# A change to a kernel

A Trainium2 kernel in Tile. Each change is traced through the code before it is run; then its result is given, and at the end why.

## The inputs

The reference program's inputs, by name, type and shape:

~~~text
x: float32 [4, 512, 512]
ctx_1024: float32 [4, 512, 256]
L0_xattn_Wq: float32 [128, 256]
L0_xattn_bq: float32 [128]
L0_xattn_Wk: float32 [128, 256]
L0_xattn_bk: float32 [128]
L0_ffn_ln1_w: float32 [512]
L0_ffn_ln2_w: float32 [512]
L0_ffn_wq: float32 [512, 2048]
L0_ffn_wk: float32 [512, 2048]
L0_ffn_wv: float32 [512, 2048]
L0_ffn_wo: float32 [2048, 512]
L0_ffn_gate_w: float32 [16, 512]
L0_ffn_eg_w: float32 [16, 352, 512]
L0_ffn_eu_w: float32 [16, 352, 512]
L0_ffn_ed_w: float32 [16, 512, 352]
L0_ffn_sg_w: float32 [704, 512]
L0_ffn_su_w: float32 [704, 512]
L0_ffn_sd_w: float32 [512, 704]
~~~

## The kernel

This version passes the check below. Parts that the changes do not touch are left out, as marked.

~~~python
import math
from contextlib import ExitStack
import concourse.bass as bass
import concourse.tile as tile
from concourse import mybir
from concourse.masks import make_identity
from concourse._compat import with_exitstack
F16 = mybir.dt.float16
F32 = mybir.dt.float32
I32 = mybir.dt.int32
U32 = mybir.dt.uint32
AF = mybir.ActivationFunctionType
ALU = mybir.AluOpType
AX = mybir.AxisListType
P = 128
B, S, D = 4, 512, 512
T = B * S
C = D // P
NT = S // P
CC = 256 // P
H, HD = 16, 128
G = 8
HG = H // G
GW = HG * HD
E, K, I = 16, 6, 352
SI = 704
# ... lines 27 to 39 stand in the diff
PS = 4096.0
GS = 8.0
LAG = 1
MLAG = 2
PSC = 1.0 / (HS * WS)
@with_exitstack
def xattn_moe_block_kernel(ctx: ExitStack, tc: tile.TileContext, x, ctxT, wqkx, bqk, ln1, ln2,
                           wqk, wv, wo, gate, ew0, ew1, ed, sgu, sd, out, stop=None):
    nc = tc.nc
    const = ctx.enter_context(tc.tile_pool(name="const", bufs=1))
    hpool = ctx.enter_context(tc.tile_pool(name="hpool", bufs=4))
    dram = ctx.enter_context(tc.tile_pool(name="dram", bufs=1, space=bass.MemoryType.DRAM))
    psum = ctx.enter_context(tc.tile_pool(name="psum", bufs=1, space=bass.MemoryType.PSUM))
    NB = dict(a=3, s=3, w=2)
    def bank(tag, name):
        return psum.tile([P, 512], F32, tag=tag, name=name, bufs=NB[tag])
    pin = tc.keep_in_program_order
    def split(hi, lo, src, scale):
        return (nc.scalar.activation(hi, src, AF.Copy, scale=scale),
                nc.vector.scalar_tensor_tensor(lo, src, scale, hi, ALU.mult, ALU.subtract))
    def split1(hi, lo, src, eng=nc.vector):
        nc.scalar.activation(hi, src, AF.Copy)
        eng.tensor_tensor(lo, src, hi, ALU.subtract)
    def mm3(o, terms, start=True, stop=True, hold=None):
        n = len(terms)
        for j, (lh, ll, rh, rl) in enumerate(terms):
            ins = nc.tensor.matmul(o, lh, rh, start=start and j == 0, stop=False)
            if hold and j == 0:
                after(ins, hold)
            nc.tensor.matmul(o, lh, rl, start=False, stop=False)
            ins = nc.tensor.matmul(o, ll, rh, start=False, stop=stop and j == n - 1)
        return ins
    def flip(o, i):
        return nc.sync.dma_start_transpose(out=o, in_=i)
    def after(ins, first):
        tc.add_manual_dep(ins.ins, first.ins.name,
                          mybir.DependencyInfo(mybir.DependencyClass.NoSync, mybir.DependencyReason.DATA),
                          reason="order on the queue")
    mhalf = const.tile([P, NT], F32, name="mhalf")
    nc.vector.memset(mhalf, -0.5)
    def rsqrt(o, v, eps):
        n = o.shape[1]
        nc.vector.tensor_scalar(o, v, eps, None, ALU.add)
        nc.gpsimd.tensor_tensor(o, o, mhalf[:, :n], ALU.pow)
    ident = const.tile([P, P], F32, name="ident")
    make_identity(nc, ident)
    tri = const.tile([P, P], F32, name="tri")
    nc.gpsimd.memset(tri, 1.0)
    nc.gpsimd.affine_select(out=tri, in_=tri, pattern=[[1, P]], compare_op=ALU.is_gt, fill=0.0,
                            base=0, channel_multiplier=-1)
    causal = const.tile([P, S], F32, name="causal")
    nc.vector.memset(causal, 0.0)
    nc.vector.tensor_scalar(causal[:, S - P:], tri, -1e9, None, ALU.mult)
    su = const.tile([P, P], F16, name="su")
    nc.vector.tensor_copy(su, tri)
    onesm = const.tile([P, P], F16, name="onesm")
    nc.vector.memset(onesm, 1.0)
    ioi = const.tile([P, E], I32, name="ioi")
    nc.gpsimd.iota(ioi, pattern=[[1, E]], base=0, channel_multiplier=0)
    ioe = const.tile([P, E], F32, name="ioe")
    nc.vector.tensor_copy(ioe, ioi)
# ... lines 101 to 120 stand in the diff
    slotu = const.tile([P, B * NT, K], U32, name="slotu")
    macc = const.tile([P, E], F16, name="macc0")
    nc.vector.memset(macc, 0.0)
    scat = []
# ... lines 125 to 131 stand in the diff
    actx = ctx.enter_context(ExitStack())
    ap_ = actx.enter_context(tc.tile_pool(name="ap", bufs=1, side="right", reuse_waits="tile"))
    at_ = actx.enter_context(tc.tile_pool(name="at", bufs=2, side="right", reuse_waits="tile"))
    asm = actx.enter_context(tc.tile_pool(name="asm", bufs=4, side="right", reuse_waits="tile"))
    stg = bpool("stg")
    wp = bpool("wp")
    wg = bpool("wg")
    hq = bpool("hq")
    vp = bpool("vp")
    he = bpool("he")
    ht = bpool("ht")
    bsm = bpool("bsm", 5)
    xp = bpool("xp")
    x2p = bpool("x2p", 1)
# ... lines 146 to 153 left out
    split(wxp[:, 0], wxp[:, 1], wx32, WS)
    bx = ap_.tile([P, 2], F32, name="bx")
    nc.sync.dma_start(bx, bqk)
    ln1b = ap_.tile([P, D], F32, name="ln1b")
    early_st = {}
    def xattn(b):
        ct32 = ctx_load(b) if b else ct0
        xt = (ap_ if b else x2p).tile([P, NT, D], F32, tag="xt" if b else "x2", name=f"xt{b}")
        nc.sync.dma_start(xt, x[b].rearrange("(t p) d -> p t d", p=P))
        if b == 0:
            nc.sync.dma_start(ln1b, ln1.partition_broadcast(P))
            for nm, src in (("wqk0", wqk[0]), ("wv0", wv[0])):
                t = vp.tile([P, NT, 2, GW], F16, tag="vt", name=f"{nm}_st")
                early_st[nm] = t.rearrange("p t a d -> p (t a d)").bitcast(F32)
                nc.sync.dma_start(early_st[nm], src)
        ctp = ap_.tile([P, 2, CC, S], F16, name="ctp")
        for j, ins in enumerate(split(ctp[:, 0], ctp[:, 1], ct32, HS)):
# ... lines 171 to 177 stand in the diff
            n = 1024 if dt is F16 else S
            if b:
                return at_.tile([P, n], dt, tag="h" if dt is F16 else "f", name=nm)
            i = used[nm] = used.get(nm, -1) + 1
            if nm in ("lx", "hd"):
                if i % 2 == 0:
# ... lines 184 to 190 stand in the diff
                    for nm in ("lnp", "ptp"))
        rs = asm.tile([P, NT], F32, name="rs4", bufs=2)
        nb = asm.tile([P, NT], F32, name="nb4", bufs=2)
        def stats():
            mv = asm.tile([P, NT, 2], F32, name="mvs", bufs=2)
            for m in range(NT):
                st = asm.tile([P, 6], F32, name="st")
                ins = nc.vector.bn_stats(st, xt[:, m, :])
                if b == 1 and m == 0:
                    after(ins, zz["hh", 0])
                nc.vector.bn_aggr(mv[:, m, :], st)
            zz["rs", b] = nc.vector.tensor_scalar(rs, mv[:, :, 1], 1e-5, 1.0 / (WS * WS), ALU.add, ALU.mult)
            nc.gpsimd.tensor_tensor(rs, rs, mhalf, ALU.pow)
            nc.vector.scalar_tensor_tensor(nb, mv[:, :, 0], -1.0, rs, ALU.mult, ALU.mult)
        def layer_norm(m):
            lx = tmp("lx", F32)
            nc.gpsimd.tensor_scalar(lx, xt[:, m, :], rs[:, m:m + 1], nb[:, m:m + 1], ALU.mult, ALU.add)
            lh, hi, lo = pair(tmp("lh", F16))
            nc.scalar.activation(hi, xt[:, m, :], AF.Identity, bias=nb[:, m:m + 1], scale=rs[:, m:m + 1])
            (nc.gpsimd if b or m > 1 else nc.vector).tensor_tensor(lo, lx, hi, ALU.subtract)
            flip(lnp[:, :, m * P:(m + 1) * P], lh)
# ... lines 212 to 216 left out
        for a in range(2):
            ps = bank("a", f"xq{b}_{a}")
            w0 = [a * CC * P + c * P for c in range(CC)]
            mm3(ps, [(wxp[:, 0, w0[c]:w0[c] + P], wxp[:, 1, w0[c]:w0[c] + P],
                      ctp[:, 0, c, :], ctp[:, 1, c, :]) for c in range(CC)],
                hold=zz["xm", 0, 3] if b == 1 and a >= 1 else None)
            t = ap_.tile([P, 2, S], F16, name=f"xqk{a}", bufs=2)
            qf = tmp("qf", F32)
            ins = nc.vector.tensor_scalar(qf, ps, PSC, bx[:, a:a + 1], ALU.mult, ALU.add)
            if b == 0:
                after(ins, zz["rs", 0])
            split1(t[:, 0], t[:, 1], qf)
            qk.append(t)
        if b == 0:
            after(nc.vector.tensor_scalar(ln1b, ln1b, HS, None, ALU.mult), zz["rs", 0])
        yield
        for m in range(NT):
            ml = slice(m * P, (m + 1) * P)
            if b:
# ... lines 236 to 238 left out
                yield
            ps = bank("s", f"en{b}_{m}")
            mm3(ps, [(qk[0][:, 0, ml], qk[0][:, 1, ml], qk[1][:, 0], qk[1][:, 1])])
            nm = asm.tile([P, 1], F32, name="nm")
            ins = nc.vector.tensor_reduce(nm, ps, AX.X, ALU.max, negate=True)
# ... lines 244 to 247 left out
            nc.scalar.activation(pm, ps, AF.Exp, bias=nm, accum_out=sm)
# ... lines 249 to 251 left out
            pn, hi, lo = pair(tmp("pn", F16))
            zz["sm", b] = split(hi, lo, pm, rc)
            zz["ptp", b] = flip(ptp[:, :, ml], pn)
            yield
        hT[b] = hpool.tile([P, 2 * C, S], F16, tag="hT", name=f"hT{b}")
        for t in range(NT):
            ps = bank("w", f"xm{b}_{t}")
            tl = slice(t * P, (t + 1) * P)
            xv = xt[:, t, :]
            zz["xm", b, t] = mm3(ps, [(lnp[:, c, tl], lnp[:, C + c, tl], ptp[:, c], ptp[:, C + c]) for c in range(C)])
            nc.vector.scalar_tensor_tensor(xv, ps, 1.0 / (WS * PS), xv, ALU.mult, ALU.add)
# ... lines 263 to 273 left out
            nc.vector.scalar_tensor_tensor(hu, xv, mv[:, 0:1], ln1b, ALU.subtract, ALU.mult)
            yield
# ... lines 276 to 282 left out
            yield
            hh, hi, lo = pair(tmp("hh", F16))
            zz["hh", b] = split(hi, lo, hu, r2[:, 1:2])[1]
            zz["hT", b] = flip(hT[b][:, :, tl], hh)
            yield
    if stop == "A":
        for b in range(B):
            for _ in xattn(b):
                pass
        return
    bg = [xattn(b) for b in range(B)]
    def step(b, n=1):
        for _ in range(n):
            next(bg[b], None)
    step(0, 99)
# ... lines 298 to 310 stand in the diff
    gtf = gtp.rearrange("p a c e -> p a (c e)")
    for j, ins in enumerate(split(gtf[:, 0], gtf[:, 1], g32, WS)):
        after(ins, zz["sm", 0][j])
    step(1, 1 + 2 * NT)
    shx = {}
    def shared_pool():
        actx.close()
        sp = ctx.enter_context(tc.tile_pool(name="sp", bufs=1, side="right", reuse_waits="tile"))
        shx["p"] = ctx.enter_context(tc.tile_pool(name="ac0", bufs=1, side="right", reuse_waits="tile"))
        shw = shx["w"] = sp.tile([P, 2, C * 2 * SI], F16, name="shw")
        sdw = shx["d"] = sp.tile([P, 2, 6 * D], F16, name="sdw")
        for j in range(0, C * 2 * SI, 1024):
            pieces.append((shw[:, :, j:min(j + 1024, C * 2 * SI)], sgu[:, j:min(j + 1024, C * 2 * SI)]))
        for j in range(0, 6 * D, 1024):
            pieces.append((sdw[:, :, j:j + 1024], sd[:, j:j + 1024]))
    def fetch(b, pool, tag, n, src, scr, nm):
        w = pool.tile([P, 2, n], F16, tag=tag, name=f"{nm}_{b}")
# ... lines 328 to 330 left out
        first = nm in early_st
        if first:
            st_ = early_st[nm]
        else:
            st_ = stg.tile([P, 1024], F32, tag="st", name=f"{nm}_st")
            ins = nc.sync.dma_start(st_[:, :n], src)
            if nm == "wqk1":
                after(ins, zz["hT", 0])
        for j, ins in enumerate(split(w[:, 0], w[:, 1], st_[:, :n], WS)):
            if first:
                after(ins, zz["sm", 0][j])
        ins = (nc.sync if nm == "wqk0" else nc.gpsimd).dma_start(scr, w.rearrange("p a n -> p (a n)"))
        if nm == "wqk0":
            after(ins, zz["ptp", 0])
# ... lines 345 to 347 left out
    def shared_weights():
        if loaded:
            dst, st_ = loaded.pop()
            for ins in split(dst[:, 0], dst[:, 1], st_, WS):
                pin(ins)
            if not pieces:
                nc.vector.tensor_copy(dst[SR:, 0, D:], dst[:SR, 1, D:])
        if pieces:
            dst, src = pieces.pop(0)
            n = src.shape[1]
            st_ = stg.tile([P, 1024], F32, tag="st", name="shst")[:, :n]
            pin(nc.gpsimd.dma_start(st_, src))
            loaded.append((dst, st_))
    def scatter(n):
# ... lines 362 to 374 stand in the diff
            sq = xp.tile([P, D], F16, tag="h2", name="rsq", bufs=1)
            nc.scalar.activation(sq, x2[:, t, :], AF.Square, scale=1.0 / math.sqrt(D),
                                 accum_out=ms[:, t:t + 1])
        rr = bsm.tile([P, NT], F32, name="rrs")
        rsqrt(rr, ms, 1e-6)
        h2T[b] = hpool.tile([P, 2 * C, S], F16, tag="hT", name=f"h2T{b}")
        for t in range(NT):
            tt = b * NT + t
# ... lines 383 to 392 stand in the diff
            nc.gpsimd.tensor_tensor(x1t, x1t, x2[:, t, :], ALU.add)
            nc.gpsimd.dma_start(r_d[b][:, t, :], x1t)
    def route2(b):
        lg = bank("s", f"lg{b}")
        for t in range(NT):
            tl = slice(t * P, (t + 1) * P)
            n = 0
            for c in range(C):
                for a in range(2):
                    for e in range(2):
                        nc.tensor.matmul(lg[:, t * E:(t + 1) * E], h2T[b][:, a * C + c, tl], gtp[:, e, c, :],
                                         start=n == 0, stop=n == 15)
                        n += 1
        bs = slice(b * NT, (b + 1) * NT)
        lgv = lg[:, :NT * E].rearrange("p (t e) -> p t e", e=E)
        mx = rp.tile([P, NT], F32, name="gmx", bufs=1)
        nc.vector.tensor_reduce(mx, lgv, AX.X, ALU.max)
        pr = rp.tile([P, NT, E], F32, name="gpr", bufs=1)
        nc.vector.tensor_tensor(pr, lgv, mx.unsqueeze(2).to_broadcast([P, NT, E]), ALU.subtract)
        nc.scalar.activation(pr, pr, AF.Exp, scale=PSC)
        sm = rp.tile([P, NT], F32, name="gsm", bufs=1)
        nc.vector.tensor_reduce(sm, pr, AX.X, ALU.add)
        rc = rp.tile([P, NT], F32, name="grc", bufs=1)
        nc.vector.reciprocal(rc, sm)
        nc.vector.tensor_tensor(pr, pr, rc.unsqueeze(2).to_broadcast([P, NT, E]), ALU.mult)
        v8 = rp.tile([P, NT, 8], F32, name="v8", bufs=1)
        i8 = rp.tile([P, NT, 8], U32, name="i8", bufs=1)
# ... lines 420 to 422 left out
        sv = rp.tile([P, NT], F32, name="gsv", bufs=1)
        nc.vector.tensor_reduce(sv, v8[:, :, :K], AX.X, ALU.add)
        rv = rp.tile([P, NT], F32, name="grv", bufs=1)
        nc.vector.reciprocal(rv, sv)
        ix = rp.tile([P, NT, K], F32, name="ix", bufs=1)
        nc.vector.tensor_copy(ix, i8[:, :, :K])
        oh = rp.tile([P, NT * K, E], F32, name="oh", bufs=1)
        nc.vector.tensor_tensor(
            oh, ix.rearrange("p t k -> p (t k)").unsqueeze(2).to_broadcast([P, NT * K, E]),
            ioe.unsqueeze(1).to_broadcast([P, NT * K, E]), ALU.is_equal)
        mf = rp.tile([P, NT, E], F32, name="mf", bufs=1)
        nc.vector.tensor_reduce(mf, oh.rearrange("p (t k) e -> p t e k", k=K), AX.X, ALU.add)
        mm = rp.tile([P, NT, E], F16, name="mm", bufs=1)
        nc.vector.tensor_copy(mm, mf)
        cs = mf
        for sft in (1, 2, 4, 8):
            nx = rp.tile([P, NT, E], F32, name="rcs", bufs=2)
            nc.vector.tensor_copy(nx[:, :, :sft], cs[:, :, :sft])
            nc.gpsimd.tensor_tensor(nx[:, :, sft:], cs[:, :, sft:], cs[:, :, :E - sft], ALU.add)
            cs = nx
        nc.gpsimd.tensor_tensor(cs, cs, mf, ALU.mult)
        nc.gpsimd.tensor_tensor(pr, pr, rv.unsqueeze(2).to_broadcast([P, NT, E]), ALU.mult)
        zz[b] = oh, mm, cs, pr
    def route3(b):
        nonlocal macc
        oh, mm, cs, pr = zz[b]
        bs = slice(b * NT, (b + 1) * NT)
        rk = bank("s", f"rk{b}")
# ... lines 451 to 465 left out
        for dst, val in ((slot, rb), (cw, pr)):
# ... lines 467 to 477 left out
    def values(b, g):
# ... lines 479 to 481 left out
        for t2 in range(0, NT, 2):
            if t2:
                yield
            ps = bank("a", f"v{b}_{g}_{t2}").rearrange("p (t d) -> p t d", t=2)
# ... lines 486 to 490 left out
    def queries(b, h):
        hb = hT[b]
        wt = fetch(b, wp, "wqk", 1024, wqk[h], wqk_d[h], f"wqk{h}").rearrange("p l (a c d) -> p l a c d", a=2, c=C)
# ... lines 494 to 502 left out
        for a, ps in enumerate(pss):
# ... lines 504 to 506 left out
    def scores(b, h):
        qk = qks[b, h]
        pt = pts[b, h] = ht.tile([P, 2 * NT, S], F16, tag="pt", name="pt")
        for t in range(NT):
            w = (t + 1) * P
            tl = slice(t * P, w)
            if t == 2:
                ps = low
            else:
                ps = bank("s", f"sc{b}_{h}_{t}")
            if t == 0:
                low, ps = ps[:, P:], ps[:, :P]
# ... lines 519 to 521 left out
            nm = bsm.tile([P, 1], F32, name="bnm")
# ... lines 523 to 529 left out
            pn = he.tile([P, 2 * w], F16, tag=f"pn{t}", name=f"pn{t}")
# ... lines 531 to 545 left out
    def project(b, g):
# ... lines 547 to 551 left out
        for t in range(NT):
            tl = slice(t * P, (t + 1) * P)
            ps = bank("w", f"wo{b}_{g}_{t}")
# ... lines 555 to 560 left out
            accs[b] = pool.tile([P, NT, D], F32, tag="hT", name=f"acc{b}")
            nc.sync.dma_start(accs[b], r_d[b])
        return accs[b]
    SH = S // 2
    def gate_up(b, half, hid, tmp):
        shw = shx["w"]
        cl = slice(half * SH, (half + 1) * SH)
        hs = hid().rearrange("p (i a s) -> p i a s", i=6, a=2)
        for ic in range(6):
            R = P if ic < 5 else SR
            def proj(ps, a):
                o0 = ic * 8 * P + a * C * P
# ... lines 573 to 575 left out
            sg, hf = t[:, :SH], t[:, SH:]
            pg = bank("a", f"sg{b}_{half}_{ic}")[:, :SH]
            proj(pg, 0)
            nc.scalar.activation(sg[:R], pg[:R], AF.Silu, scale=PSC)
            if ic < 5:
                pu = bank("w", f"su{b}_{half}_{ic}")[:, :SH]
# ... lines 582 to 592 left out
    def shared_down(b, half, hs, last=False):
        sdw = shx["d"]
        acc = residual(b)
        for t in range(half * NT // 2, (half + 1) * NT // 2):
            tl = slice(t * P - half * SH, (t + 1) * P - half * SH)
            ps = bank("s", f"sy{b}_{t}")
            mm3(ps, [(hs[:, ic, 0, tl], hs[:, ic, 1, tl],
                      sdw[:, 0, ic * D:(ic + 1) * D], sdw[:, 1, ic * D:(ic + 1) * D]) for ic in range(5)], stop=False)
            nc.tensor.matmul(ps, hs[:, 5, 0, tl], sdw[:, 0, 5 * D:], start=False, stop=False)
            nc.tensor.matmul(ps, hs[:SR, 5, 1, tl], sdw[:SR, 0, 5 * D:], start=False, stop=True)
            nc.vector.scalar_tensor_tensor(acc[:, t], ps, 1.0 / (GS * WS), acc[:, t], ALU.mult, ALU.add)
            if last:
                store(b * NT + t, acc[:, t])
    def early():
        return (lambda: ht.tile([P, 2 * NT, S], F16, tag="pt", name="hs0").rearrange("p k s -> p (k s)")[:, :12 * SH],
                lambda: stg.tile([P, 1024], F32, tag="st", name="sg0")[:, :2 * SH])
    NH = B * H
    for n in range(NH + LAG):
        if n < NH:
            b, h = divmod(n, H)
            if h == 0:
                for j in range(1, b + 1):
                    step(j, 99)
                if b == B - 1:
                    shared_pool()
            parts = [queries(b, h)]
            if h % HG == 0:
                parts.append(values(b, h // HG))
# ... lines 621 to 624 left out
            for p in parts:
                for _ in p:
# ... lines 627 to 634 left out
        if 0 <= m < NH:
# ... lines 636 to 638 left out
                    project(b, 0)
                project(b, h // HG)
            if n == NH:
                hs0.append(gate_up(0, 1, *early()))
            if h == H - 1:
                route1(b, x2s[b])
                if stop == "B":
                    nc.sync.dma_start(out[b].rearrange("(t p) d -> p t d", p=P), x2s[b])
        if m >= H:
            b, h = divmod(m - H, H)
            if h == 3:
                route2(b)
            elif h == 4:
# ... lines 652 to 657 stand in the diff
    if stop == "B":
        return
    for half in range(2):
        shared_down(0, half, hs0[half])
    bctx.close()
    st2 = ctx.enter_context(tc.tile_pool(name="st2", bufs=2, side="right", reuse_waits="tile"))
    def shared_up(b, half):
        return gate_up(b, half, lambda: st2.tile([P, 12 * SH], F16, name="hs"),
                       lambda: st2.tile([P, 2 * SH], F32, name="sgt"))
    def shared(b, half):
        shared_down(b, half, shared_up(b, half))
    route2(B - 1)
    route3(B - 1)
# ... lines 671 to 717 stand in the diff
    mt = ms1.tile([P, E], F32, name="mt")
    nc.vector.tensor_reduce(mt, gt, AX.X, ALU.add)
    cs = mt
    for sft in (1, 2, 4, 8):
        nx = ms1.tile([P, E], F32, name=f"cs{sft}")
        nc.vector.tensor_copy(nx[:, :sft], cs[:, :sft])
        nc.vector.tensor_tensor(nx[:, sft:], cs[:, sft:], cs[:, :E - sft], ALU.add)
        cs = nx
    tot = ms1.tile([1, 1], I32, name="tot")
    nc.vector.tensor_copy(tot, cs[0:1, E - 1:E])
    fl = ms1.tile([P, E], F32, name="fl")
    nc.vector.tensor_scalar(fl, cs, iop, None, ALU.is_le)
    ex = ms1.tile([P, 1], F32, name="ex")
    nc.vector.tensor_reduce(ex, fl, AX.X, ALU.add)
    nc.vector.tensor_tensor(fl, fl, mt, ALU.mult)
    eb = ms1.tile([P, 1], F32, name="eb")
    nc.vector.tensor_reduce(eb, fl, AX.X, ALU.add)
# ... lines 735 to 853 stand in the diff
            acc = residual(tt // NT)[:, tt % NT]
# ... lines 855 to 897 stand in the diff
def host_layout(i):
    import numpy as np
    f = {k: np.asarray(v) for k, v in i.items()}
    g = lambda n: f["L0_ffn_" + n]
    r = {}
    r["x"] = f["x"]
    r["ctxT"] = f["ctx_1024"].transpose(0, 2, 1).reshape(B, CC, P, S).transpose(0, 2, 1, 3)
    r["wqkx"] = np.stack([_pc(f["L0_xattn_Wq"].T, CC), _pc(f["L0_xattn_Wk"].T, CC)], 1)
    r["bqk"] = np.stack([f["L0_xattn_bq"], f["L0_xattn_bk"]], 1)
    r["ln1"] = g("ln1_w")
    r["ln2"] = g("ln2_w")
    r["wqk"] = np.stack([g(n).reshape(C, P, H, HD).transpose(2, 1, 0, 3) for n in ("wq", "wk")], 2)
    r["wv"] = g("wv").reshape(C, P, G, GW).transpose(2, 1, 0, 3)
    r["wo"] = g("wo").reshape(G, HG, P, D).transpose(0, 2, 1, 3)
# ... lines 912 to 919 stand in the diff
    cols = [w[:, :, j * P:(j + 1) * P].reshape(P, C * P) for j in range(5) for w in (sg, su)]
    cols.append(np.concatenate([sg[:, :, 5 * P:], su[:, :, 5 * P:]], 2).reshape(P, C * P))
    r["sgu"] = np.concatenate(cols, 1)
    r["sd"] = _pc(np.pad(g("sd_w").T, ((0, 6 * P - SI), (0, 0))), 6).reshape(P, 6 * D)
    return {k: np.ascontiguousarray(v) for k, v in r.items()}
_OUTS = [((B, S, D), "float32")]
def kernel(**inputs):
    import numpy as _np
    import concourse.bacc as _bacc
    import concourse.tile as _tile
    from concourse import mybir as _mybir
    from concourse.bass_utils import run_bass_kernel_spmd as _run
    nc = _bacc.Bacc("TRN2", target_bir_lowering=False, num_devices=1)
    arrays, args = {}, []
    for name, a in host_layout(inputs).items():
        arrays[f"in_{name}_dram"] = a
        args.append(nc.dram_tensor(f"in_{name}_dram", a.shape, _mybir.dt.from_np(a.dtype), kind="ExternalInput").ap())
    for i, (shape, dtype) in enumerate(_OUTS):
        dt = _mybir.dt.from_np(_np.dtype(dtype))
        args.append(nc.dram_tensor(f"out_{i}_dram", shape, dt, kind="ExternalOutput").ap())
# ... lines 940 to 943 left out
~~~

## The check

Each version is built for the chip and then run in the instruction-level simulator with its race detector on. The run must end, and the outputs must be finite and agree with the reference within bounds. A version can fail by a data race, a semaphore race, a deadlock, NaN or inf, wrong values, a read of memory that it has not written, or a refusal by the build. The simulator fills memory that was never written with NaN and refuses most reads of bytes that still belong to an earlier tile. Tile gives a tile its slot at its first write; tiles of one tag take their slots in the order in which the code first writes them, while other ready work may be reordered; a deadlock over slots is found when the kernel is built. The race detector takes semaphore waits and drains, with what follows from them, as order. Queue order serves between TensorE's matmuls and transposes, except in the row-tile case below; on another engine it does not order a compute instruction's write after an earlier compute instruction's read, whatever the distance. It also counts as data races, when nothing orders them, two engines on one PSUM bank and 32-partition quadrant, reads included; two matmuls from different row tiles of one tiling mode into one bank and quadrant; and two Pool instructions in which different Q7 cores both read or both write the same 16 partitions, the cores being counted from each operand's start partition. A wait on an engine's compute instruction covers its earlier compute instructions. Most reads of SBUF or PSUM bytes last written under another tensor's name are refused, padding included.

## Change 1, to the kernel above

~~~diff
--- before.py
+++ after.py
@@ -27,13 +27,14 @@
 G2 = 2 * I
 IP = 3 * P
 SR = SI - 5 * P
-SCAP = 6
-XN = 8
-ON = 61
 LB = T // P
-NS = E * SCAP
-XB = XN * P + 1
-YX = XB + NS * P
+CAP = 832
+FB = CAP // P
+HB = CAP - FB * P
+CUTS = (0, FB // 2 * P, CAP)
+CW = CAP - CUTS[1]
+ON = 60
+ROWS = E * T + 1
 WS = 256.0
 HS = 16.0
 VS = 64.0
@@ -101,20 +102,20 @@
     kp1 = const.tile([P, K], F32, name="kp1")
     nc.vector.tensor_scalar(kp1, ioe[:, :K], 1.0, None, ALU.add)
     ebase = const.tile([P, E], F32, name="ebase")
-    nc.vector.tensor_scalar(ebase, ioe, float(T), None, ALU.mult)
-    tokid = const.tile([P, B * NT], I32, name="tokid")
-    nc.gpsimd.iota(tokid, pattern=[[P, B * NT]], base=0, channel_multiplier=1)
+    nc.vector.tensor_scalar(ebase, ioe, float(T), 1.0, ALU.mult, ALU.add)
+    iopi = const.tile([P, 1], I32, name="iopi")
+    nc.gpsimd.iota(iopi, pattern=[[0, 1]], base=0, channel_multiplier=1)
     iop = const.tile([P, 1], F32, name="iop")
-    nc.vector.tensor_copy(iop, tokid[:, 0:1])
+    nc.vector.tensor_copy(iop, iopi)
     hid_d = [dram.tile([P, NT, D], F32, name=f"hid_d{b}") for b in range(B)]
     x1_d = [dram.tile([P, NT, D], F32, name=f"x1_d{b}") for b in range(B)]
     wqk_d = [dram.tile([P, 2048], F16, name=f"wqk_d{h}") for h in range(H)]
     wv_d = [dram.tile([P, 8 * GW], F16, name=f"wv_d{g}") for g in range(G)]
     wo_d = [dram.tile([P, 2 * HG * D], F16, name=f"wo_d{g}") for g in range(G)]
-    h2_d = dram.tile([T + 1, 2 * D], F16, name="h2_d")
+    xs_d = dram.tile([ROWS, 2 * D], F16, name="xs_d")
     r_d = [dram.tile([P, NT, D], F32, name=f"r_d{b}") for b in range(B)]
-    l_d = dram.tile([(E * LB + 1) * P, 1], I32, name="l_d")
-    y_d = dram.tile([YX + (ON - XN) * P, D], F32, name="y_d")
+    y_d = dram.tile([E * CAP + 1, D], F32, name="y_d")
+    yo_d = dram.tile([ROWS, D], F32, name="yo_d")
     cw = const.tile([P, B * NT, K], F32, name="cw")
     tid = const.tile([P, B * NT, K], F32, name="tid")
     slot = const.tile([P, B * NT, K], F32, name="slot")
@@ -125,7 +126,9 @@
     zz = {}
     hT = [None] * B
     h2T = [None] * B
-    rp = ctx.enter_context(tc.tile_pool(name="rp", bufs=1))
+    rctx = ctx.enter_context(ExitStack())
+    rp = rctx.enter_context(tc.tile_pool(name="rp", bufs=1, reuse_waits="tile"))
+    h2ps = {}
     bctx = ctx.enter_context(ExitStack())
     def bpool(name, bufs=2):
         return bctx.enter_context(tc.tile_pool(name=name, bufs=bufs, reuse_waits="tile"))
@@ -171,7 +174,7 @@
             if b == 1:
                 after(ins, zz["sm", 0][j])
         spare = dict(pm=[(he, "pe3"), (xp, "h2"), (he, "pe3"), (xp, "x1t")],
-                     lx=[(wg, "wo")], pn=[(hq, "qk0"), (hq, "qk1")], lh=[(he, "pn3"), (xp, "h2p")])
+                     lx=[(wg, "wo")], pn=[(hq, "qk0"), (hq, "qk1")], lh=[(he, "pn3"), (rp, "h2p")])
         spare.update(hu=spare["pm"], qf=spare["pm"], hd=spare["lx"], hh=spare["lh"])
         used = {}
         def tmp(nm, dt):
@@ -184,7 +187,7 @@
                     used[nm, 0] = wg.tile([P, 1024], F32, tag="wo", name=nm)
                 return used[nm, 0][:, i % 2 * S:(i % 2 + 1) * S]
             pool, tag = spare[nm][i % len(spare[nm])]
-            return pool.tile([P, n], dt, tag=tag, name=nm, bufs=1 if tag in ("h2", "x1t") else None)
+            return pool.tile([P, n], dt, tag=tag, name=nm, bufs={"h2": 1, "x1t": 1, "h2p": 4}.get(tag))
         def pair(t):
             return t, t[:, :S], t[:, S:]
         lnp, ptp = ((ap_ if b else ht).tile([P, 2 * C, S], F16, tag=nm if b else "pt", name=f"{nm}{b}")
@@ -298,13 +301,10 @@
     ln2b = const.tile([P, D], F32, name="ln2b")
     nc.sync.dma_start(ln2b, ln2.partition_broadcast(P))
     after(nc.vector.tensor_scalar(ln2b, ln2b, HS, None, ALU.mult), zz["sm", 0][1])
-    dumi = xp.tile([P, E * LB + 1], I32, tag="x1t", name="dumi", bufs=1)
-    nc.vector.memset(dumi, T)
-    nc.gpsimd.dma_start(l_d.rearrange("(p n) o -> p (n o)", p=P), dumi)
-    zrow = const.tile([1, 2 * D], F16, name="zrow")
+    zrow = xp.tile([1, D], F32, tag="x1t", name="zrow", bufs=1)
     nc.vector.memset(zrow, 0.0)
-    nc.gpsimd.dma_start(h2_d[T:T + 1, :], zrow)
-    nc.gpsimd.dma_start(y_d[XN * P:XB, :], zrow.bitcast(F32))
+    nc.gpsimd.dma_start(y_d[0:1, :], zrow)
+    nc.gpsimd.dma_start(yo_d[0:1, :], zrow)
     g32 = const.tile([P, C * E], F32, name="g32")
     nc.sync.dma_start(g32, gate)
     gtp = const.tile([P, 2, C, E], F16, name="gtp")
@@ -362,13 +362,18 @@
         while scat and n:
             tt, k = scat.pop(0)
             ins = nc.gpsimd.indirect_dma_start(
-                out=l_d, out_offset=bass.IndirectOffsetOnAxis(ap=slotu[:, tt, k:k + 1], axis=0),
-                in_=tokid[:, tt:tt + 1], in_offset=None)
+                out=xs_d, out_offset=bass.IndirectOffsetOnAxis(ap=slotu[:, tt, k:k + 1], axis=0),
+                in_=h2ps[tt], in_offset=None)
             tc.declare_no_dep(ins.ins, group="scat", reason="the slots differ")
             tc.add_to_no_dep_group("scat", ins.ins)
             scats.append(ins)
             n -= 1
     scats = []
+    def pad_rows(e):
+        r = e * T + CAP + 1 - 3 * HB
+        dst = xs_d[r:r + 3 * HB, :].rearrange("r d -> (r d)").rearrange("(p a n) -> p a n", p=P, a=2)
+        src = causal[:, :S - P].bitcast(F16).unsqueeze(1).to_broadcast([P, 2, 2 * (S - P)])
+        nc.gpsimd.dma_start(dst, src)
     def route1(b, x2):
         ms = bsm.tile([P, NT], F32, name="rms")
         for t in range(NT):
@@ -383,10 +388,8 @@
             tl = slice(t * P, (t + 1) * P)
             h2 = xp.tile([P, D], F32, tag="h2", name="h2", bufs=1)
             nc.vector.scalar_tensor_tensor(h2, x2[:, t, :], rr[:, t:t + 1], ln2b, ALU.mult, ALU.mult)
-            h2p = xp.tile([P, 2 * D], F16, tag="h2p", name="h2p")
+            h2p = h2ps[tt] = rp.tile([P, 2 * D], F16, tag="h2p", name="h2p", bufs=4)
             split1(h2p[:, :D], h2p[:, D:], h2, nc.vector if b == B - 1 else nc.gpsimd)
-            q = nc.sync if b == B - 1 else nc.gpsimd
-            q.dma_start(h2_d[tt * P:(tt + 1) * P, :], h2p)
             zz["flip"] = flip(h2T[b][:, :, tl], h2p)
             x1t = xp.tile([P, D], F32, tag="x1t", name="x1t", bufs=1)
             nc.gpsimd.dma_start(x1t, x1_d[b][:, t, :])
@@ -652,6 +655,8 @@
                 route3(b)
             scatter(2)
             shared_weights()
+        if n < E:
+            pad_rows(n)
         if n < NH:
             b, h = divmod(n, H)
             step(min(b + 1, B - 1), 2 if h < 10 else 1)
@@ -671,47 +676,47 @@
     scatter(B * NT * K)
     for half in range(2):
         shared(1, half)
+    rctx.close()
+    xin = ctx.enter_context(tc.tile_pool(name="xin", bufs=3, reuse_waits="tile"))
     mw = ctx.enter_context(tc.tile_pool(name="mw", bufs=2, reuse_waits="tile"))
     mp = ctx.enter_context(tc.tile_pool(name="mp", bufs=2, reuse_waits="tile"))
     ms1 = ctx.enter_context(tc.tile_pool(name="ms1", bufs=1, reuse_waits="tile"))
-    NG = C * G2
-    def part(dst, src, first=False):
+    GA = G2 - HB
+    NA = C * GA
+    def part(dsts, src, n, first=False):
         st_ = mw.tile([P, IP * 4], F32, tag="est", name="est", bufs=3)
-        n = dst.shape[2]
         src(st_[:, :n])
-        for ins in split(dst[:, 0], dst[:, 1], st_[:, :n], WS):
-            if first:
-                pin(ins)
+        o = 0
+        for hi, lo in dsts:
+            w = math.prod(hi.shape[1:])
+            v = st_[:, o:o + w]
+            if len(hi.shape) == 3:
+                v = v.rearrange("p (a b) -> p a b", a=hi.shape[1])
+            for ins in split(hi, lo, v, WS):
+                if first:
+                    pin(ins)
+            o += w
     def weights(load, first=False):
-        wt = mw.tile([P, 2, NG], F16, name="wt")
+        wt = mw.tile([P, 2, NA], F16, name="wt")
+        wb = mw.tile([P, C, 2, HB], F16, name="wb")
         dt = mw.tile([P, 2, 3 * D], F16, name="dt")
         for j in range(2):
-            part(wt[:, :, j * G2 * 2:(j + 1) * G2 * 2], lambda o, j=j: load(o, (ew0, ew1)[j]), first)
-        part(dt, lambda o: load(o, ed), first)
-        return wt, dt
+            cl, ca = slice(j * 2, j * 2 + 2), slice(j * 2 * GA, (j + 1) * 2 * GA)
+            part([(wt[:, 0, ca], wt[:, 1, ca]), (wb[:, cl, 0], wb[:, cl, 1])],
+                 lambda o, j=j: load(o, (ew0, ew1)[j]), 2 * G2, first)
+        part([(dt[:, 0], dt[:, 1])], lambda o: load(o, ed), 3 * D, first)
+        return wt, wb, dt
     def static_weights(e):
         def load(dst, src):
             nc.sync.dma_start(dst, src[e * P:(e + 1) * P, :])
         return weights(load, e == 0)
-    lrows = l_d.rearrange("(r n) o -> r (n o)", n=P)
-    lt = ms1.tile([NS, P], I32, name="lt")
-    for e in range(E):
-        nc.sync.dma_start(lt[e * SCAP:(e + 1) * SCAP, :], lrows[e * LB:e * LB + SCAP, :])
-    ids = ms1.tile([P, NS], U32, name="ids")
-    def to_ids(dst, src, n, nm):
-        f = ms1.tile([P, P], F32, name=nm)
-        nc.vector.tensor_copy(f[:n], src)
-        ps = bank("s", nm + "p")
-        nc.tensor.transpose(ps[:, :n], f[:n], ident[:n, :n])
-        nc.vector.tensor_copy(dst, ps[:, :n])
-    to_ids(ids, lt, NS, "ltf")
     cps = bank("s", "cnt")
     nc.tensor.matmul(cps[:, :E], onesm, macc, start=True, stop=True)
     cnt = ms1.tile([P, E], F32, name="cnt")
     nc.vector.tensor_copy(cnt, cps[:, :E])
-    NL = LB - SCAP
+    NL = LB - FB
     thr = ms1.tile([P, NL], F32, name="thr")
-    nc.vector.tensor_scalar(thr, ioe[:, SCAP:], float(P), None, ALU.mult)
+    nc.vector.tensor_scalar(thr, ioe[:, FB:], float(P), float(CAP), ALU.mult, ALU.max)
     gt = ms1.tile([P, E, NL], F32, name="gt")
     nc.vector.tensor_tensor(gt, cnt.unsqueeze(2).to_broadcast([P, E, NL]),
                             thr.unsqueeze(1).to_broadcast([P, E, NL]), ALU.is_gt)
@@ -735,119 +740,142 @@
     ri = ms1.tile([P, 1], F32, name="ri")
     nc.vector.scalar_tensor_tensor(ri, ex, float(LB), iop, ALU.mult, ALU.add)
     nc.vector.tensor_tensor(ri, ri, eb, ALU.subtract)
-    nc.vector.tensor_scalar(ri, ri, float(SCAP), float(E * LB), ALU.add, ALU.min)
-    riu = ms1.tile([P, 1], U32, name="riu")
-    nc.vector.tensor_copy(riu, ri)
-    lo_ = ms1.tile([P, P], I32, name="lo_")
-    nc.gpsimd.indirect_dma_start(out=lo_, out_offset=None, in_=lrows,
-                                 in_offset=bass.IndirectOffsetOnAxis(ap=riu, axis=0))
-    oids = ms1.tile([P, P], U32, name="oids")
-    to_ids(oids, lo_, P, "lof")
+    nc.vector.tensor_scalar(ri, ri, float(FB), float(E * LB - 1), ALU.add, ALU.min)
     nc.vector.tensor_scalar(ex, ex, float(E - 1), None, ALU.min)
-    dg = ms1.tile([P, P], F16, name="dg")
-    nc.vector.tensor_scalar(dg, ident, ex, None, ALU.mult)
-    wps = bank("s", "wix")
-    nc.tensor.matmul(wps[:, :P], onesm, dg, start=True, stop=True)
-    wxf = ms1.tile([P, P], F32, name="wxf")
-    nc.vector.tensor_scalar(wxf, wps[:, :P], float(P), iop, ALU.mult, ALU.add)
-    wix = ms1.tile([P, P], U32, name="wix")
-    nc.vector.tensor_copy(wix, wxf)
+    def spread(v, base, nm):
+        dg = ms1.tile([P, P], F16, tag="dg", name=nm + "d")
+        nc.vector.tensor_scalar(dg, ident, v, None, ALU.mult)
+        wps = bank("s", nm + "p")
+        nc.tensor.matmul(wps[:, :P], onesm, dg, start=True, stop=True)
+        wf = ms1.tile([P, P], F32, tag="wf", name=nm + "f")
+        nc.vector.tensor_scalar(wf, wps[:, :P], float(P), iop, ALU.mult, ALU.add)
+        w = ms1.tile([P, P], U32, name=nm)
+        nc.vector.tensor_scalar(w, wf, base, None, ALU.add)
+        return w
+    wix = spread(ex, 0.0, "wix")
+    xix = spread(ri, 1.0, "xix")
+    xts = {}
+    def rows_in(e, h):
+        lo, hi = CUTS[h], CUTS[h + 1]
+        t = xts[e, h] = xin.tile([P, 2 * C, hi - lo], F16, tag="xT", name="xT")
+        flip(t, xs_d[1 + e * T + lo:1 + e * T + hi, :])
     nxt = static_weights(0)
+    rows_in(0, 0)
+    rows_in(0, 1)
     for half in range(2):
         shared(2, half)
-    adj = ms1.tile([P, E], F32, name="adj")
-    nc.vector.tensor_tensor(adj, cs, mt, ALU.subtract)
-    nc.vector.tensor_scalar(adj, adj, float(P), -float(SCAP * P), ALU.mult, ALU.add)
+    sf, tf = (v.rearrange("p t k -> p (t k)") for v in (slot, tid))
+    rk, lt = (ms1.tile([P, B * NT * K], F32, name=nm) for nm in ("rkk", "rlt"))
     yru = ms1.tile([P, B * NT, K], U32, name="yru")
     yrc = ms1.tile([P, B * NT, K], U32, name="yrc")
-    for b in range(B):
-        sha = [P, NT * K, E]
-        sl = slice(b * NT, (b + 1) * NT)
-        tf = tid[:, sl].rearrange("p t k -> p (t k)")
-        oha = ms1.tile(sha, F32, name="oha")
-        nc.vector.tensor_tensor(oha, tf.unsqueeze(2).to_broadcast(sha), ioe.unsqueeze(1).to_broadcast(sha),
-                                ALU.is_equal)
-        nc.vector.tensor_tensor(oha, oha, adj.unsqueeze(1).to_broadcast(sha), ALU.mult)
-        bx = ms1.tile([P, NT * K], F32, name="bx")
-        nc.vector.tensor_reduce(bx, oha, AX.X, ALU.add)
-        rk = ms1.tile([P, NT * K], F32, name="rkk")
-        nc.vector.scalar_tensor_tensor(rk, tf, -float(T), slot[:, sl].rearrange("p t k -> p (t k)"),
-                                       ALU.mult, ALU.add)
-        ge = ms1.tile([P, NT * K], F32, name="ge")
-        nc.vector.tensor_scalar(ge, rk, float(SCAP * P), None, ALU.is_ge)
-        nc.vector.tensor_tensor(bx, bx, rk, ALU.add)
-        yr = ms1.tile([P, NT * K], F32, name="yr")
-        nc.vector.scalar_tensor_tensor(yr, tf, float(SCAP * P), rk, ALU.mult, ALU.add)
-        nc.vector.tensor_scalar(yr, yr, float(XB), None, ALU.add)
-        dv = ms1.tile([P, NT * K], F32, name="dv")
-        nc.vector.scalar_tensor_tensor(dv, bx, float(XN * P), yr, ALU.min, ALU.subtract)
-        nc.vector.tensor_tensor(dv, dv, ge, ALU.mult)
-        nc.vector.tensor_tensor(dv, dv, yr, ALU.add)
-        nc.vector.tensor_copy(yrc[:, sl].rearrange("p t k -> p (t k)"), dv)
-        nc.vector.scalar_tensor_tensor(ge, bx, float(XN * P), ge, ALU.is_ge, ALU.mult)
-        nc.vector.tensor_scalar(bx, bx, float(YX - 2 * XN * P), None, ALU.add)
-        nc.vector.tensor_tensor(bx, bx, ge, ALU.mult)
-        nc.vector.tensor_scalar(bx, bx, float(XN * P), None, ALU.add)
-        nc.vector.tensor_copy(yru[:, sl].rearrange("p t k -> p (t k)"), bx)
-    hns = []
-    for j in range(3):
-        t = ms1.tile([P, 2, IP], F16, name=f"hn{j}")
-        nc.vector.memset(t, 0.0)
-        hns.append(t)
+    nc.vector.scalar_tensor_tensor(rk, tf, -float(T), sf, ALU.mult, ALU.add)
+    nc.vector.tensor_scalar(lt, rk, float(CAP + 1), None, ALU.is_lt)
+    nc.vector.scalar_tensor_tensor(rk, tf, float(CAP), rk, ALU.mult, ALU.add)
+    nc.vector.tensor_tensor(rk, rk, lt, ALU.mult)
+    nc.vector.tensor_copy(yrc.rearrange("p t k -> p (t k)"), rk)
+    nc.vector.tensor_tensor(lt, sf, lt, ALU.mult)
+    nc.vector.tensor_tensor(lt, sf, lt, ALU.subtract)
+    nc.vector.tensor_copy(yru.rearrange("p t k -> p (t k)"), lt)
     RI = (P, P, I - 2 * P)
     pend = []
     count = [0]
-    def item(wt, dt, idx, row):
+    def gate_up_rows(wt, wb, xT, w, half):
         n = count[0]
         count[0] += 1
-        xg = mp.tile([P, 2 * D], F16, name="xg", bufs=4)
-        nc.gpsimd.indirect_dma_start(out=xg, out_offset=None, in_=h2_d,
-                                     in_offset=bass.IndirectOffsetOnAxis(ap=idx, axis=0))
-        xT = mp.tile([P, 2 * C, P], F16, name="xT", bufs=3)
-        flip(xT, xg)
-        pg = bank("a", f"g{n}")[:, :I]
-        pu = bank("w", f"u{n}")[:, :I]
+        xh, xl = [xT[:, c, :w] for c in range(C)], [xT[:, C + c, :w] for c in range(C)]
+        hT = mp.tile([P, 3, 2 * CW], F16, name="hT_e")
+        m = w - half
+        def cut(ic, R, hf):
+            nc.scalar.activation(hT[:R, ic, :w], hf, AF.Copy)
+            nc.vector.tensor_tensor(hT[:R, ic, w + half:2 * w], hf[:, :m], hT[:R, ic, :m], ALU.subtract)
+            if half:
+                nc.vector.tensor_tensor(hT[:R, ic, w:w + half], hf[:, m:], hT[:R, ic, m:w], ALU.subtract)
+        for ic in range(2):
+            pg = bank("a", f"g{n}_{ic}")[:, :w]
+            pu = bank("w", f"u{n}_{ic}")[:, :w]
+            for ps, o in ((pg, 2 * ic * P), (pu, (2 * ic + 1) * P)):
+                mm3(ps, [(wt[:, 0, c * GA + o:c * GA + o + P], wt[:, 1, c * GA + o:c * GA + o + P], xh[c], xl[c])
+                         for c in range(C)])
+            sg = mp.tile([P, CW], F32, name="sg")[:, :w]
+            nc.scalar.activation(sg, pg, AF.Silu, scale=PSC)
+            hf = mp.tile([P, CW], F32, name="hf")[:, :w]
+            nc.vector.scalar_tensor_tensor(hf, pu, GS * PSC, sg, ALU.mult, ALU.mult)
+            cut(ic, P, hf)
+        pa = bank("a", f"g{n}_2")[:, :w]
+        pb = bank("w", f"u{n}_2")[:, :w]
+        mm3(pa, [(wt[:, 0, c * GA + 4 * P:c * GA + 5 * P], wt[:, 1, c * GA + 4 * P:c * GA + 5 * P], xh[c], xl[c])
+                 for c in range(C)])
         for c in range(C):
-            for o, o0 in ((pg, c * G2), (pu, c * G2 + I)):
-                nc.tensor.matmul(o, xT[:, c], wt[:, 0, o0:o0 + I], start=c == 0, stop=False)
-                nc.tensor.matmul(o, xT[:, c], wt[:, 1, o0:o0 + I], start=False, stop=False)
-            for o, o0 in ((pg, c * G2), (pu, c * G2 + I)):
-                nc.tensor.matmul(o, xT[:, C + c], wt[:, 0, o0:o0 + I], start=False, stop=c == C - 1)
-        sg = mp.tile([P, I], F32, name="sg")
-        nc.scalar.activation(sg, pg, AF.Silu, scale=PSC)
-        hf = mp.tile([P, I], F32, name="hf")
-        nc.vector.scalar_tensor_tensor(hf, pu, GS * PSC, sg, ALU.mult, ALU.mult)
-        hn = hns[n % 3]
-        split1(hn[:, 0, :I], hn[:, 1, :I], hf)
-        hhT = mp.tile([P, 6, P], F16, name="hhT", bufs=3)
-        flip(hhT, hn.rearrange("p a d -> p (a d)"))
-        pend.append((n, hhT, dt, row))
-        down(MLAG)
-    def down(keep):
-        while len(pend) > keep:
-            n, hhT, dt, row = pend.pop(0)
-            ps = bank("s", f"y{n}")
-            mm3(ps, [(hhT[:R, ic], hhT[:R, 3 + ic], dt[:R, 0, ic * D:(ic + 1) * D], dt[:R, 1, ic * D:(ic + 1) * D])
-                     for ic, R in enumerate(RI)])
-            yt = mp.tile([P, D], F32, name="yt")
+            w2 = wb[:, c].rearrange("p a d -> p (a d)")
+            nc.tensor.matmul(pb, w2, xh[c], start=c == 0, stop=False)
+            nc.tensor.matmul(pb, w2, xl[c], start=False, stop=c == C - 1)
+        M, Q = P // 2, P // 4
+        hf = mp.tile([P, CW], F32, name="hf")[:, :w]
+        sa = mp.tile([P, CW], F32, name="sg")[:, :w]
+        nc.scalar.activation(sa[M:], pa[:M], AF.Silu, scale=PSC)
+        nc.vector.scalar_tensor_tensor(hf[:M], pa[M:], GS * PSC, sa[M:], ALU.mult, ALU.mult)
+        sb = mp.tile([P, D], F32, tag="sb", name="sb")[:, :w]
+        nc.scalar.activation(sb[:M], pb[M:], AF.Copy)
+        nc.vector.tensor_tensor(sb[:M], pb[:M], sb[:M], ALU.add)
+        nc.scalar.activation(sa[Q:M], sb[:Q], AF.Silu, scale=PSC)
+        nc.vector.scalar_tensor_tensor(hf[M:M + Q], sb[Q:M], GS * PSC, sa[Q:M], ALU.mult, ALU.mult)
+        cut(2, M + Q, hf[:M + Q])
+        return hT
+    def down_rows(dt, hT, lo, n, ll, put):
+        ps = bank("s", f"y{lo}")
+        yt = mp.tile([P, D], F32, name="yt")
+        if n == P:
+            mm3(ps, [(hT[:R, ic, lo:lo + P], hT[:R, ic, ll:ll + P],
+                      dt[:R, 0, ic * D:(ic + 1) * D], dt[:R, 1, ic * D:(ic + 1) * D]) for ic, R in enumerate(RI)])
             nc.scalar.activation(yt, ps, AF.Copy, scale=1.0 / (GS * WS))
-            nc.sync.dma_start(y_d[row:row + P, :], yt)
-    def extra_weights(o):
+        else:
+            for ic, R in enumerate(RI):
+                for a in range(2):
+                    nc.tensor.matmul(ps, hT[:R, ic, lo:lo + 2 * n], dt[:R, a, ic * D:(ic + 1) * D],
+                                     start=ic == a == 0, stop=ic == 2 and a == 1)
+            y2 = mp.tile([P, D], F32, tag="sb", name="y2")
+            nc.scalar.activation(y2[:n], ps[n:], AF.Copy, scale=1.0 / (GS * WS))
+            nc.vector.scalar_tensor_tensor(yt[:n], ps[:n], 1.0 / (GS * WS), y2[:n], ALU.mult, ALU.add)
+        put(yt[:n])
+    def flush():
+        while pend:
+            down_rows(*pend.pop(0))
+    def expert(wd, e):
+        wt, wb, dt = wd
+        def put(r):
+            return lambda yt: nc.sync.dma_start(y_d[r:r + yt.shape[0], :], yt)
+        for h in range(2):
+            w = CUTS[h + 1] - CUTS[h]
+            half = w % P
+            hT = gate_up_rows(wt, wb, xts.pop((e, h)), w, half)
+            flush()
+            for lo in range(0, w, P):
+                pend.append((dt, hT, lo, min(P, w - lo), w + half + lo, put(1 + e * CAP + CUTS[h] + lo)))
+            yield
+    def extra(o):
         def load(dst, src):
             nc.gpsimd.indirect_dma_start(out=dst, out_offset=None, in_=src,
                                          in_offset=bass.IndirectOffsetOnAxis(ap=wix[:, o:o + 1], axis=0))
-        return weights(load)
-    def extra(o, wd, row):
-        item(*wd, oids[:, o:o + 1], row)
+        wt, wb, dt = weights(load)
+        xg = mp.tile([P, 2 * D], F16, tag="yg", name="xg", bufs=3)
+        nc.gpsimd.indirect_dma_start(out=xg, out_offset=None, in_=xs_d,
+                                     in_offset=bass.IndirectOffsetOnAxis(ap=xix[:, o:o + 1], axis=0))
+        xT = xin.tile([P, 2 * C, P], F16, tag="xT", name="xTo")
+        flip(xT, xg)
+        hT = gate_up_rows(wt, wb, xT, P, 0)
+        def put(yt):
+            nc.gpsimd.indirect_dma_start(out=yo_d, out_offset=bass.IndirectOffsetOnAxis(ap=xix[:, o:o + 1], axis=0),
+                                         in_=yt, in_offset=None)
+        down_rows(dt, hT, 0, P, P, put)
     gathered = []
     late = set(range(B * NT - NT // 2, B * NT))
-    def gather(k, idx, rows, tts=range(B * NT)):
+    def gather(k, idx, src, tts=range(B * NT)):
         for tt in tts:
-            yg = mp.tile([P, D], F32, name="yg", bufs=4)
-            nc.gpsimd.indirect_dma_start(out=yg, out_offset=None, in_=y_d[:rows, :],
+            yg = mp.tile([P, D], F32, tag="yg", name="yg", bufs=3)
+            nc.gpsimd.indirect_dma_start(out=yg, out_offset=None, in_=src,
                                          in_offset=bass.IndirectOffsetOnAxis(ap=idx[:, tt, k:k + 1], axis=0))
             gathered.append((k, tt, yg))
-            add(3)
+            add(2)
     def add(keep):
         while len(gathered) > keep:
             k, tt, yg = gathered.pop(0)
@@ -855,43 +883,33 @@
             pin(nc.vector.scalar_tensor_tensor(acc, yg, cw[:, tt, k:k + 1], acc, ALU.mult, ALU.add))
             if k == K - 1 and tt not in late:
                 store(tt, acc)
-    work = []
     for e in range(E):
-        work.append((e, None))
-        if e * XN // (E - K) != (e + 1) * XN // (E - K) and e < E - K:
-            work.append((None, e * XN // (E - K)))
-    load = lambda e, o: static_weights(e) if o is None else extra_weights(o)
-    for i, (e, o) in enumerate(work):
         wd = nxt
-        for j in range(SCAP if o is None else 1):
-            if o is None:
-                n = e * SCAP + j
-                item(*wd, ids[:, n:n + 1], XB + n * P)
-            else:
-                extra(o, wd, o * P)
-            if j == 0 and i + 1 < len(work):
-                nxt = load(*work[i + 1])
-            if o is None and e > E - K and j >= MLAG:
-                gather(e - (E - K) - 1, yrc, XB + e * SCAP * P, range(4 * (j - MLAG), 4 * (j - MLAG) + 4))
+        for h, _ in enumerate(expert(wd, e)):
+            if e + 1 < E:
+                rows_in(e + 1, h)
+                if h == 0:
+                    nxt = static_weights(e + 1)
+            if e > E - K:
+                gather(e - (E - K) - 1, yrc, y_d[:1 + e * CAP, :], range(8 * h, 8 * h + 8))
     hs = shared_up(B - 1, 0)
-    down(0)
+    flush()
     add(0)
     shared_down(B - 1, 0, hs)
-    gather(K - 1, yrc, YX, range((B - 1) * NT))
+    gather(K - 1, yrc, y_d, range((B - 1) * NT))
     add(0)
     hs = shared_up(B - 1, 1)
-    gather(K - 1, yrc, YX, range((B - 1) * NT, B * NT))
+    gather(K - 1, yrc, y_d, range((B - 1) * NT, B * NT))
     add(0)
     shared_down(B - 1, 1, hs, last=True)
     late.clear()
     if stop is None or stop == "all":
         rv = nc.values_load(tot[0:1, 0:1], min_val=0, max_val=E * NL)
-        with tc.If(rv > XN):
-            for o in range(XN, ON):
-                extra(o, extra_weights(o), YX + (o - XN) * P)
-            down(0)
+        with tc.If(rv > 0):
+            for o in range(ON):
+                extra(o)
             for k in range(K):
-                gather(k, yru, YX + (ON - XN) * P)
+                gather(k, yru, yo_d)
             add(0)
 def _pc(a, n):
     return a.reshape(n, 128, -1).transpose(1, 0, 2)
@@ -912,8 +930,12 @@
     for n in ("wqk", "wv", "wo"):
         r[n] = r[n].reshape(r[n].shape[0], P, -1)
     r["gate"] = _pc(g("gate_w").T, C).reshape(P, C * E)
-    egu = np.concatenate([g("eg_w"), g("eu_w")], 1).transpose(0, 2, 1)
-    r["ew0"], r["ew1"] = egu.reshape(E, 2, 2, P, G2).transpose(1, 0, 3, 2, 4).reshape(2, E * P, 2 * G2)
+    eg, eu = g("eg_w"), g("eu_w")
+    cuts = (0, P, 2 * P, 2 * P + P // 2, I)
+    egu = np.concatenate([w[:, i:j] for i, j in zip(cuts, cuts[1:]) for w in (eg, eu)], 1).transpose(0, 2, 1)
+    egu = egu.reshape(E, 2, 2, P, G2).transpose(1, 0, 3, 2, 4)
+    r["ew0"], r["ew1"] = np.concatenate([egu[..., :G2 - 64].reshape(2, E * P, -1),
+                                         egu[..., G2 - 64:].reshape(2, E * P, -1)], 2)
     ed = np.pad(g("ed_w").transpose(0, 2, 1), ((0, 0), (0, IP - I), (0, 0)))
     r["ed"] = ed.reshape(E, 3, P, D).transpose(0, 2, 1, 3).reshape(E * P, 3 * D)
     sg, su = (_pc(g(n).T, C) for n in ("sg_w", "su_w"))
~~~

### Trace

1. Hunks in diff order.
 - Constants: CAP=832, FB=6, HB=64, CUTS=(0,384,832), CW=448, ON=60, ROWS=32769.
 - `ebase` gains +1, and `iopi` replaces `tokid`.
 - DRAM: `xs_d` [32769,1024] F16, `y_d` [13313,512] and `yo_d` [32769,512] replace `h2_d`, `l_d` and the old `y_d`.
 - `rp` becomes closable, and `h2p` moves from `xp` to `rp` with 4 slots.
 - The zero row goes to row 0 of `y_d` and `yo_d`.
 - `scatter` writes whole h2 rows; `pad_rows` is new.
 - Expert phase: `xin` pool, split weights (`wt`, `wb`), `spread`, new row indices, `gate_up_rows`, `down_rows`, `expert`, `extra`, gathers.
 - Host layout of `ew0`/`ew1`.

2. Slots of `h2p`. `route1(0)` runs at m=15 and fills four slots. `route3(0)` runs at m=20, and `scatter(2)` at m=20..31 issues 24, which is NT*K. At m=31, `route1(1)` stands before the last `scatter(2)`. Does its fourth `h2p` wait for a scatter written later in the code? If the last two scatters read tt=3, it does. Those scatters need `slotu` and an `h2p` written long before, and nothing from `route1(1)`. No pin or `after` ties them to it. They are ready work and can go first, so no cycle is closed. The same holds at m=47 and m=63.

3. `xattn(0)` also uses `(rp, "h2p")`, shape [P,1024] F16, with bufs taken from `{"h2p": 4}`, as in `route1`. Shapes and counts agree, and these tiles precede `route1`.

4. Closing `rp`. `rctx.close()` follows `bctx.close()` and `scatter(B * NT * K)`, so the order is last in, first out. `slot`, `tid` and `cw` are in `const`. `macc` is read later by the `cnt` matmul; the lines that renew it in `route3` are left out, so its pool is undecided here.

5. Rows of `xs_d`. slot = e*2048 + 1 + rank, maximum 32768, inside ROWS. `pad_rows(e)`: r = 2048e+641, 192 rows of 1024 = 196608 elements; the source is 128*2*768 = 196608, from the zero part of `causal` (384 F32 = 768 F16). Ranks 640..831 therefore get zeros at n=0..15, before the first scatter at n=21. Scatters skip dependencies only among themselves, so pads precede them.

6. Is every row read by `rows_in` written? It reads ranks 0..831. An expert with fewer than 640 tokens would leave rows count..639 unwritten. The mean is 2048*6/16 = 768, so the margin is 128 rows. The counts depend on inputs that the code does not give; the old scheme expected about eight blocks over 768, which suggests a narrow spread. This stays a possible fault, not a certain one.

7. Transpose. `flip(t, xs_d[...])` takes 384 or 448 rows, both multiples of 16, of a 2-byte dtype, into SBUF [P,8,w] from sync. That meets the Trainium skill's DMA page on transposes. The read follows the scatters through the DRAM tile's dependencies.

8. Weights. Host columns: g128,u128,g128,u128,g64,u64 | g32,u32. GA=640. Each half row is 2*640 + 2*64 = 1408 = 2*G2, the load width, and `est` holds 1536. Offsets 0/128, 256/384 and 512 match. `w2` is 64 hi + 64 lo columns, so pb[:64]+pb[64:] restores the sum.

9. Third chunk. `sa[64:]` is Silu of pa[64:]: is that the gate? The columns at offset 512 are g64 then u64, so pa[:64] is the gate and pa[64:] is the up half. The code applies Silu to `pa[M:]` and multiplies `pa[M:]` again: `nc.vector.scalar_tensor_tensor(hf[:M], pa[M:], ...)`. `nc.scalar.activation(sa[M:], pa[:M], ...)` settles it: the source is pa[:M].

10. Correction to step 9: Silu reads pa[:64] and writes sa[64:], so hf[:64] = up*silu(gate), as wanted. For pb, sb[:32] is gate and sb[32:64] up; sa[32:64] and sb[32:64] start in one quadrant. Each Vector instruction has one PSUM input at most. ACT and DVE reads of pa and pb are chained through sa and sb, so no bank is read by two engines at once.

11. `cut` and `down_rows`. w=384: half=0, lo part at 384..767. w=448: hi 0..447, lo of the tail 448..511, lo of the rest 512..895, which ends at 2*CW. At lo=384 n=64, columns 384:512 are hi and lo of 64 tokens; ps[:64]+ps[64:] sums them. The other blocks use ll=512+lo, up to 896. RI[2]=96 matches hT[:96].

12. Slots in the loop. `xin` holds 3: (0,0), (0,1), then (1,0) after (0,0) is popped and read. `hT_e` has 2: each `flush` frees the older. `dt` of e-1 is last used by the flush in e, h=0, before `static_weights(e+1)`. `yg` has 3 and `add(2)` keeps two. No cycle.

13. Gathers. At e=11, h=0 the flush has written all of expert 10, so y_d[:1+11*832] is complete for k=0; k=1..4 follow likewise at e=12..15, and k=5 after the final flush. This needs ascending experts per k, whose lines are left out. Index: rk<833 gives e*832+1+rank, otherwise 0, the zeroed row.

14. Overflow path. `thr` starts at max(768,832). Unused columns clamp to block 255, row 32768 at most. It runs only if a count exceeds 832. A taken branch would read unwritten rows past a count in the last block, again decided by data.

15. That fits by about 1,000, before any `macc` tiles of `route3`. In the first phase `rp` grows 8192 while `xp` loses 4096 and `const` about 2 KiB, which is small.

16. Weighing. No fault is certain on the printed lines. Unwritten `xs_d` rows (steps 6 and 14) depend on the counts, and `macc` and the space sum rest partly on left-out lines. The riskiest new access is the transpose of `xs_d`, closed for ranks from 640 by `pad_rows` and below that by counts near 768. The forecast is a pass.

Verdict before the run: it passes the check (chance of passing: 70 in 100).

### Result

The version passed the check. It also gave the right result on a Trainium2 chip.

## Why change 1 passed

A near version produced NaN or inf:

~~~text
NonfiniteError: xs_d_135 has 36864 nan elements, 8.035714285714286%
~~~

From that version to this one (the hunks that bear on the fault; 8 others are left out):

~~~diff
--- before.py
+++ after.py
@@ -368,4 +370,9 @@
             n -= 1
     scats = []
+    def pad_rows(e):
+        r = e * T + CAP + 1 - 3 * HB
+        dst = xs_d[r:r + 3 * HB, :].rearrange("r d -> (r d)").rearrange("(p a n) -> p a n", p=P, a=2)
+        src = causal[:, :S - P].bitcast(F16).unsqueeze(1).to_broadcast([P, 2, 2 * (S - P)])
+        nc.gpsimd.dma_start(dst, src)
     def route1(b, x2):
         ms = bsm.tile([P, NT], F32, name="rms")
@@ -649,4 +656,6 @@
             scatter(2)
             shared_weights()
+        if n < E:
+            pad_rows(n)
         if n < NH:
             b, h = divmod(n, H)
~~~

The likeliest break was the transposed read of expert rows: `flip(t, xs_d[1 + e * T + lo:1 + e * T + hi, :])` takes 832 rows for every expert, whatever its token count, while the scatters write only rows that have a token.

The near version lacks `pad_rows`. Its message reports 36864 NaN, 8.0357 per cent, so the read held 458752 elements: 448 rows of 1024, the second cut (384 to 832). The NaN fill 36 whole rows, which likely means an expert with 796 tokens; the message names no expert.

`pad_rows` closes this. It writes 192 zero rows from `e * T + CAP + 1 - 3 * HB`, that is 2048e+641, covering ranks 640 to 831. The source is the 384 zero F32 columns of `causal`. It is called at n=0..15, while the first scatter comes at n=21, so real rows replace zeros. The no-dependency group names only the scatters.

The rule, from the check and the message, is that the simulator fills memory never written with NaN, and a read of `xs_d` rows that still hold it fails. An expert under 640 tokens would still leave rows unwritten below the pad; the passing run met none in the rows it read (a smaller count is not run). The chip gave the right result.

The trace in hindsight. Step 5 decided it, with 2048e+641, 192 rows and ranks 640 to 831 all correct. Step 9 is false in "The code applies Silu to `pa[M:]`": the Silu source is `pa[:M]`, as step 10 then says.

Step 6 rested on a guess about counts; the run settles that none left a gap in this input. Step 4 on `macc` and step 13 on ascending experts rested on left-out lines, and the right result shows no fault in either; which pool holds `macc` it leaves undecided. The 211808 bytes of step 15 leave out any `macc` tiles of `route3`, with the `ac0` tile partly assumed; the build accepted the space. The slot question of step 2 closed as it said. Step 14's unwritten rows in a taken overflow branch were not exercised: the loop runs all 60 columns, and the unused ones read block 255, whose rows nothing writes unless expert 15 is nearly full, so the passing run most likely did not take the branch.

To carry over. When per-token gathers are replaced by reads of a fixed number of rows per expert, compare that number with the rows the scatter surely writes, and check that padding covers the gap and is written before the scatter.
